# A change to a kernel

A Trainium2 kernel in raw Bass. Each change is traced through the code before it is run; then its result is given, and at the end why.

## The inputs

From the reference program:

~~~python
kernel_name = 'mk_gnn_resnorm_d4_gnn_r64_02f18a'
~~~

The reference program's inputs, by name, type and shape:

~~~text
x: float32 [100000, 64]
src: int32 [50000]
dst: int32 [50000]
edge_attr_32: float32 [50000, 32]
edge_attr_64: float32 [50000, 64]
edge_type_10: int32 [50000]
L0_gnn_W1: float32 [64, 128]
L0_gnn_b1: float32 [128]
L0_gnn_W2: float32 [128, 64]
L0_gnn_b2: float32 [64]
L1_gnn_W_out: float32 [64, 64]
L1_gnn_b_out: float32 [64]
L1_gnn_attn_w: float32 [128]
L1_gnn_res_W: float32 [64, 64]
L1_gnn_res_b: float32 [64]
L2_gnn_relation_weight: float32 [10, 64, 64]
L2_gnn_res_fc_w: float32 [64, 64]
L2_gnn_res_fc2_w: float32 [64, 64]
L3_gnn_mW1: float32 [160, 128]
L3_gnn_mb1: float32 [128]
L3_gnn_mW2: float32 [128, 64]
L3_gnn_mb2: float32 [64]
L3_gnn_uW1: float32 [128, 128]
L3_gnn_ub1: float32 [128]
L3_gnn_uW2: float32 [128, 64]
L3_gnn_ub2: float32 [64]
~~~

## The kernel

This version passes the check below. Parts that the changes do not touch are left out, as marked.

~~~python
from contextlib import ExitStack
import concourse.bass as bass
from concourse import mybir
F32 = mybir.dt.float32
BF16 = mybir.dt.bfloat16
FP16 = mybir.dt.float16
I32 = mybir.dt.int32
ALU = mybir.AluOpType
ACT = mybir.ActivationFunctionType
AX_X = mybir.AxisListType.X
P = 128
NODES = 100000
# ... lines 13 to 16 left out
RELS = 10
# ... lines 18 to 23 left out
EDGE_BLOCK = TILES * P
# ... lines 25 to 27 left out
DEEP = 4
assert BLOCKS % 2 == 0
assert NODE_BLOCKS == EDGE_BLOCKS and NODE_TAIL * ROWS == NODES % NODE_BLOCK
CHUNKS = -(-EDGE_BLOCKS * TILES // P)
# ... lines 32 to 59 left out
    def done(self, at):
        return self.part(at, self.step)
# ... lines 62 to 69 left out
    def done(self, at):
        return at.i * self.step + (self.base[at.k] + self.step)
# ... lines 72 to 110 left out
def build(nc, ctx, ins, out):
# ... lines 112 to 166 left out
    with ExitStack() as c:
# ... lines 168 to 175 left out
        turned = [pb(c, f"turned{k}", [P, CHUNKS * P]) for k in range(3)]
# ... lines 177 to 186 left out
        rows_turned = sem("index_rows_turned")
# ... lines 188 to 202 left out
        with nc.Block() as block:
# ... lines 204 to 250 left out
            def _(pe):
                pe.wait_ge(ident_set, 2)
                pe.wait_ge(prep, 5)
                for a in range(3):
                    for k in range(CHUNKS):
                        last = nc.tensor.transpose(turned[a][:, k * P:(k + 1) * P], rows_f[:, a, k, :], ident[:, :])
# ... lines 257 to 262 left out
            def _(dve):
# ... lines 264 to 273 left out
                nc.vector.tensor_tensor(same_f[:, :, :], dst_rows[:, :, :], next_rows[:, :, :], ALU.is_equal).then_inc(prep, 1)
# ... lines 275 to 282 left out
                nc.vector.tensor_copy(src_idx[:, :], turned[0][:, :]).then_inc(prep, 1)
                nc.vector.tensor_copy(put_idx[:, :], turned[2][:, :]).then_inc(prep, 1)
                nc.vector.tensor_scalar(real[:, :], turned[1][:, :], float(NODES), None, ALU.is_lt).then_inc(prep, 1)
                nc.vector.tensor_copy(dst_raw[:, :], turned[1][:, :]).then_inc(prep, 1)
                dve.wait_ge(prep, 9)
                nc.vector.tensor_tensor(dst_idx[:, :], turned[1][:, :], real[:, :], ALU.mult).then_inc(prep, 1)
# ... lines 289 to 292 left out
    with ExitStack() as c:
# ... lines 294 to 314 left out
        with nc.Block() as block:
# ... lines 316 to 319 left out
            def _(dve):
# ... lines 321 to 332 left out
                def one_hot(t, h, before):
                    if before is not None:
                        dve.wait_ge(counted[h], before)
                    nc.vector.tensor_scalar(is_part[:, h], number_h[:, 0:P], part_f[:, bass.ds(t, 1)], None,
                                            ALU.is_equal).then_inc(hot[h], 1)
                    nc.vector.tensor_scalar(is_col[:, h], number_h[:, :], col_f[:, bass.ds(t, 1)], None,
                                            ALU.is_equal).then_inc(hot[h], 1)
# ... lines 340 to 387 left out
        for at in last_blocks():
# ... lines 389 to 484 left out
    class Rows:
        def __init__(self, c, source, sides):
# ... lines 487 to 494 left out
            self.turned, self.staged = sig.get("rows_turned"), sig.get("staged")
# ... lines 496 to 505 left out
        def gather(self, pool, at):
            pool.wait_ge(self.index_staged[at], self.index_staged.done(at))
            if (at - DEEP).exists:
                pool.wait_ge(self.turned[at - DEEP], self.turned.done(at - DEEP))
# ... lines 510 to 547 left out
    def sum_phase(source):
        with ExitStack() as c:
# ... lines 550 to 553 left out
            rows_t = [pb(c, f"es_rows_t{h}", [D, EDGE_BLOCK]) for h in range(2)]
            back_t = [pb(c, f"es_back_t{h}", [P, TILES, D]) for h in range(2)]
            loaded = sig.landing("edges_loaded", 16)
            gathered, turned, staged, scattered = io.gathered, io.turned, io.staged, io.scattered
            scanned, turned_back = sig.get("scanned"), sig.get("turned_back")
            start_set = sem(f"start_set_{source.name}")
            with nc.Block() as block:
# ... lines 561 to 572 left out
                def _(pe):
                    def turn(at):
# ... lines 575 to 578 left out
                        for t in range(TILES):
                            last = nc.tensor.transpose(rows_t[at.h][:, t * P:(t + 1) * P], io.rows[:, at.k, t, :], ident[:, :])
                        last.then_inc(turned[at], 1)
# ... lines 582 to 591 left out
                def _(dve):
                    nc.vector.memset(start[:, :], 0.0).then_inc(start_set, 1)
                    dve.wait_ge(start_set, 1)
                    def sum_up(at):
                        dve.wait_ge(turned[at], turned.done(at))
# ... lines 597 to 603 left out
                        nc.vector.tensor_tensor_scan(scan[:, at.h, :], same[:, at.k, :], rows_t[at.h][:, :], carry,
# ... lines 605 to 613 left out
                    over_blocks(act, (stage, 1))
            sig.end_phase()
    def attention_phase(source, relations):
        with ExitStack() as c:
            io = Rows(c, source, 2)
            same = sb(c, "ea_same", [P, DEEP, EDGE_BLOCK], BF16)
            low = sb(c, "ea_low", [P, 2, EDGE_BLOCK], BF16)
            rows_s = sb(c, "ea_rows_s", [P, DEEP, EDGE_BLOCK])
            peak = sb(c, "ea_peak", [P, 2, EDGE_BLOCK + 1])
            fall = sb(c, "ea_fall", [P, 2, EDGE_BLOCK])
            fell = sb(c, "ea_fell", [P, 2, EDGE_BLOCK])
            below = sb(c, "ea_below", [P, 2, EDGE_BLOCK])
            decay = sb(c, "ea_decay", [P, 2, EDGE_BLOCK])
            weight = sb(c, "ea_weight", [D, 2, EDGE_BLOCK])
            terms = sb(c, "ea_terms", [P, 2, EDGE_BLOCK])
            scan = sb(c, "ea_scan", [P, 2, EDGE_BLOCK])
            guard = sb(c, "ea_guard", [P, 2, TILES])
            share = sb(c, "ea_share", [P, 2, TILES])
            start = sb(c, "ea_start", [P, 2])
            rows_t = [pb(c, f"ea_rows_t{h}", [P, EDGE_BLOCK]) for h in range(2)]
            proj_t = [pb(c, f"ea_proj_t{h}", [P, EDGE_BLOCK]) for h in range(2)]
            score_t = [pb(c, f"ea_score_t{h}", [P, EDGE_BLOCK]) for h in range(2)]
            back_t = [pb(c, f"ea_back_t{h}", [P, TILES, P]) for h in range(2)]
            loaded = sig.landing("edges_loaded", 16 * (4 if relations else 1))
            gathered, turned, staged, scattered = io.gathered, io.turned, io.staged, io.scattered
            copied = sig.get("rows_copied")
            projected = sig.get("projected", RELS if relations else 1)
            scored, lowered, peaked, peak_kept = sig.get("scored"), sig.get("lowered"), sig.get("peaked"), sig.get("peak_kept")
            falls, fallen, belows = sig.get("falls"), sig.get("fallen"), sig.get("belows")
            decayed, weighed, termed = sig.get("decayed"), sig.get("weighed", 2), sig.get("termed")
            scanned, turned_back = sig.get("scanned"), sig.get("turned_back")
            guarded, shared, activated = sig.get("guarded"), sig.get("shared"), sig.get("activated")
            start_set = sem(f"start_set_{source.name}")
            if relations:
                masked = sb(c, "ea_masked", [P, RELS, EDGE_BLOCK])
                kind = sb(c, "ea_kind", [P, 2, EDGE_BLOCK], I32)
                feats = sb(c, "ea_feats", [P, 2, TILES, P])
                bent = sb(c, "ea_bent", [D, 2, EDGE_BLOCK])
                pair = sb(c, "ea_pair", [D, 2, EDGE_BLOCK])
                masks_made, paired = sig.get("masks_made", RELS), sig.get("paired")
                zeros_set = sem("feature_zeros_set")
                value = rows_s
            else:
                score_s = sb(c, "ea_score_s", [P, 2, EDGE_BLOCK])
                value = sb(c, "ea_value", [P, DEEP, EDGE_BLOCK])
                valued = sig.get("valued")
            with nc.Block() as block:
                @block.sync
                def _(sp):
                    if relations:
                        sp.wait_ge(zeros_set, 1)
                    def load(at):
                        if (at - DEEP).exists:
                            sp.wait_ge(lowered[at - DEEP], lowered.done(at - DEEP))
                            sp.sem_inc(sp_passed, 1)
                        sp.dma_start(same[:, at.k, :], edge_flags(at, P)).then_inc(loaded[at], 16)
                        if not relations:
                            return
                        if (at - 2).exists:
                            sp.wait_ge(masks_made[at - 2], masks_made.done(at - 2))
                            sp.sem_inc(sp_passed, 1)
                            sp.wait_ge(projected[at - 2], projected.done(at - 2))
                            sp.sem_inc(sp_passed, 1)
                        moves = edge_features(ins["edge_attr_64"], at, lambda p, t: feats[p, at.h, t, D:P])
                        types = ins["edge_type_10"]
                        if at.is_last:
                            left = EDGES - (BLOCKS - 1) * EDGE_BLOCK
                            moves.append((kind[:, at.h, 0:left], types[EDGES - left:EDGES].partition_broadcast(P)))
                        else:
                            moves.append((kind[:, at.h, :],
                                          types[bass.ds(at.times(EDGE_BLOCK), EDGE_BLOCK)].partition_broadcast(P)))
                        for to, of in moves:
                            sp.dma_start(to, of).then_inc(loaded[at], 16)
                    over_blocks(sp, (load, 0))
                @block.gpsimd
                def _(pool):
                    io.run(pool, 5 if relations else 4)
                @block.tensor
                def _(pe):
                    def turn(at):
# ... lines 694 to 699 stand in the diff
                        last.then_inc(turned[at], 1)
                    def project_relations(at):
                        pe.wait_ge(loaded[at], loaded.done(at))
                        if (at - 2).exists:
                            pe.wait_ge(paired[at - 2], paired.done(at - 2))
                        for t in range(TILES):
                            nc.tensor.matmul(proj_t[at.h][:, t * P:(t + 1) * P], feats[:, at.h, t, :], ident[:, :],
                                             start=(t == 0), stop=False, skip_group_check=True)
                        for r in range(RELS):
                            pe.wait_ge(masks_made[at], masks_made.part(at, r + 1))
                            nc.tensor.matmul(proj_t[at.h][:, :], rel2[:, r, :], masked[:, r, :], start=False,
                                             stop=(r == RELS - 1), skip_group_check=True).then_inc(projected[at], 1)
                    def project(at):
                        pe.wait_ge(copied[at], copied.done(at))
                        if (at - 2).exists:
                            pe.wait_ge(valued[at - 2], valued.done(at - 2))
                        nc.tensor.matmul(proj_t[at.h][:, :], w_out2[:, :], rows_s[:, at.k, :], start=True,
                                         stop=True).then_inc(projected[at], 1)
                    def score_relations(at):
                        pe.wait_ge(paired[at], paired.done(at))
                        if (at - 2).exists:
                            pe.wait_ge(belows[at - 2], belows.done(at - 2))
                        nc.tensor.matmul(score_t[at.h][:, :], ones[0:D, :], pair[:, at.h, :], start=True,
                                         stop=True).then_inc(scored[at], 1)
                    def score(at):
                        pe.wait_ge(valued[at], valued.done(at))
                        if (at - 2).exists:
                            pe.wait_ge(activated[at - 2], activated.done(at - 2))
                        nc.tensor.matmul(score_t[at.h][:, :], attn_all[:, :], value[:, at.k, :], start=True,
                                         stop=True).then_inc(scored[at], 1)
                    def turn_back(at):
                        pe.wait_ge(scanned[at], scanned.done(at))
                        if (at - 2).exists:
                            pe.wait_ge(staged[at - 2], staged.done(at - 2))
                        pe.sem_inc(pe_passed, 1)
                        for t in range(TILES):
                            last = nc.tensor.transpose(back_t[at.h][:, t, :], scan[:, at.h, t * P:(t + 1) * P], ident[:, :])
                        last.then_inc(turned_back[at], 1)
                    if relations:
                        over_blocks(pe, (turn, 0), (turn_back, 4), (score_relations, 2), (project_relations, 1))
                    else:
                        over_blocks(pe, (turn_back, 3), (project, 1), (turn, 0), (score, 1))
                @block.scalar
                def _(act):
                    def copy_rows(at):
# ... lines 745 to 751 stand in the diff
                        nc.scalar.activation(rows_s[:, at.k, :], rows_t[at.h][:, :], ACT.Copy).then_inc(copied[at], 1)
                    def bend(at):
                        act.wait_ge(projected[at], projected.done(at))
                        if (at - 2).exists:
                            act.wait_ge(paired[at - 2], paired.done(at - 2))
                        nc.scalar.activation(bent[:, at.h, :], proj_t[at.h][D:P, :], ACT.Tanh).then_inc(activated[at], 1)
                    def add_bias(at):
                        act.wait_ge(projected[at], projected.done(at))
                        if (at - DEEP).exists:
                            act.wait_ge(termed[at - DEEP], termed.done(at - DEEP))
                        nc.scalar.activation(value[:, at.k, :], proj_t[at.h][:, :], ACT.Identity,
                                             bias=b_out2[:, 0:1]).then_inc(valued[at], 1)
                    def gelu(at):
                        act.wait_ge(scored[at], scored.done(at))
                        if (at - 2).exists:
                            act.wait_ge(belows[at - 2], belows.done(at - 2))
                        nc.scalar.activation(score_s[:, at.h, :], score_t[at.h][:, :], ACT.Gelu).then_inc(activated[at], 1)
                    def weigh(at):
                        act.wait_ge(fallen[at], fallen.done(at))
                        if (at - 2).exists:
                            act.wait_ge(scanned[at - 2], scanned.done(at - 2))
                        nc.scalar.activation(decay[:, at.h, :], fell[:, at.h, :], ACT.Exp).then_inc(decayed[at], 1)
                        act.wait_ge(belows[at], belows.done(at))
                        if (at - 2).exists:
                            act.wait_ge(termed[at - 2], termed.done(at - 2))
                        nc.scalar.activation(weight[:, at.h, :], below[0:D, at.h, :], ACT.Exp).then_inc(weighed[at], 1)
                        nc.scalar.activation(terms[D:P, at.h, :], below[D:P, at.h, :], ACT.Exp).then_inc(weighed[at], 1)
                    if relations:
                        over_blocks(act, (bend, 2), (weigh, 3), (copy_rows, 0))
                    else:
                        over_blocks(act, (weigh, 2), (add_bias, 1), (copy_rows, 0), (gelu, 1))
                @block.vector
                def _(dve):
                    nc.vector.memset(start[:, 0:1], LOW).then_inc(start_set, 1)
                    nc.vector.memset(start[:, 1:2], 0.0).then_inc(start_set, 1)
                    if relations:
# ... lines 788 to 800 stand in the diff
                        if (at - 2).exists:
                            dve.wait_ge(scored[at - 2], scored.done(at - 2))
                        nc.vector.tensor_tensor(pair[:, at.h, :], proj_t[at.h][0:D, :], bent[:, at.h, :],
                                                ALU.mult).then_inc(paired[at], 1)
                    def carry_peak(at):
                        dve.wait_ge(loaded[at], loaded.done(at))
                        if (at - 2).exists:
                            dve.wait_ge(falls[at - 2], falls.done(at - 2))
                        nc.vector.tensor_scalar(low[:, at.h, :], same[:, at.k, :], -1.0, -LOW, ALU.add,
                                                ALU.mult).then_inc(lowered[at], 1)
                        carried = start[:, 0:1]
                        if (at - 1).exists:
                            dve.wait_ge(peaked[at - 1], peaked.done(at - 1))
                            carried = peak[:, 1 - at.h, EDGE_BLOCK:EDGE_BLOCK + 1]
                        if (at - 2).exists:
                            dve.wait_ge(fallen[at - 2], fallen.done(at - 2))
                            dve.wait_ge(belows[at - 2], belows.done(at - 2))
                            dve.wait_ge(peak_kept[at - 1], peak_kept.done(at - 1))
                        nc.vector.tensor_copy(peak[:, at.h, 0:1], carried).then_inc(peak_kept[at], 1)
                    def scores_of(at):
                        return score_t[at.h][:, :] if relations else score_s[:, at.h, :]
                    def raise_peak(at):
                        if relations:
                            dve.wait_ge(scored[at], scored.done(at))
                        else:
                            dve.wait_ge(activated[at], activated.done(at))
                        dve.wait_ge(lowered[at], lowered.done(at))
                        dve.wait_ge(peak_kept[at], peak_kept.done(at))
                        nc.vector.tensor_tensor_scan(peak[:, at.h, 1:EDGE_BLOCK + 1], low[:, at.h, :], scores_of(at),
                                                     peak[:, at.h, 0:1], ALU.add, ALU.max).then_inc(peaked[at], 1)
                    def soften(at):
                        dve.wait_ge(peaked[at], peaked.done(at))
                        nc.vector.tensor_tensor(fall[:, at.h, :], peak[:, at.h, 0:EDGE_BLOCK], low[:, at.h, :],
                                                ALU.add).then_inc(falls[at], 1)
                        if (at - 2).exists:
                            dve.wait_ge(weighed[at - 2], weighed.done(at - 2))
                        nc.vector.tensor_tensor(below[:, at.h, :], scores_of(at), peak[:, at.h, 1:EDGE_BLOCK + 1],
                                                ALU.subtract).then_inc(belows[at], 1)
                        dve.wait_ge(falls[at], falls.done(at))
                        if (at - 2).exists:
                            dve.wait_ge(decayed[at - 2], decayed.done(at - 2))
                        nc.vector.tensor_tensor(fell[:, at.h, :], fall[:, at.h, :], peak[:, at.h, 1:EDGE_BLOCK + 1],
                                                ALU.subtract).then_inc(fallen[at], 1)
                    def weigh_values(at):
                        dve.wait_ge(weighed[at], weighed.done(at))
                        dve.wait_ge(decayed[at], decayed.done(at))
                        if (at - 2).exists:
                            dve.wait_ge(scanned[at - 2], scanned.done(at - 2))
                        nc.vector.tensor_tensor(terms[0:D, at.h, :], weight[:, at.h, :], value[0:D, at.k, :],
                                                ALU.mult).then_inc(termed[at], 1)
                    def sum_up(at):
                        dve.wait_ge(termed[at], termed.done(at))
                        carried = start[:, 1:2]
                        if (at - 1).exists:
                            dve.wait_ge(scanned[at - 1], scanned.done(at - 1))
                            carried = scan[:, 1 - at.h, EDGE_BLOCK - 1:EDGE_BLOCK]
                        if (at - 2).exists:
                            dve.wait_ge(turned_back[at - 2], turned_back.done(at - 2))
                        nc.vector.tensor_tensor_scan(scan[:, at.h, :], decay[:, at.h, :], terms[:, at.h, :], carried,
                                                     ALU.mult, ALU.add).then_inc(scanned[at], 1)
                    def guard_sums(at):
                        dve.wait_ge(turned_back[at], turned_back.done(at))
                        if (at - 2).exists:
                            dve.wait_ge(shared[at - 2], shared.done(at - 2))
                        nc.vector.tensor_scalar(guard[:, at.h, :], back_t[at.h][:, :, D], 1e-20, None,
                                                ALU.max).then_inc(guarded[at], 1)
                    def invert_sums(at):
                        dve.wait_ge(guarded[at], guarded.done(at))
                        if (at - 2).exists:
                            dve.wait_ge(staged[at - 2], staged.done(at - 2))
                        nc.vector.reciprocal(share[:, at.h, :], guard[:, at.h, :]).then_inc(shared[at], 1)
                    def share_out(at):
                        dve.wait_ge(shared[at], shared.done(at))
                        if (at - DEEP).exists:
                            dve.wait_ge(scattered[at - DEEP], scattered.done(at - DEEP))
                        nc.vector.tensor_tensor(io.back[:, at.k], back_t[at.h][:, :, 0:D],
                                                share[:, at.h, :].unsqueeze(2).to_broadcast([P, TILES, D]),
                                                ALU.mult).then_inc(staged[at], 1)
                    if relations:
                        over_blocks(dve, (pair_up, 2), (carry_peak, 2), (mask, 1), (guard_sums, 4), (raise_peak, 2),
# ... lines 881 to 885 left out
    def message_phase(source):
        with ExitStack() as c:
# ... lines 888 to 890 left out
            rows_s = sb(c, "em_rows_s", [P, 2, EDGE_BLOCK])
# ... lines 892 to 896 left out
            rows_t = [pb(c, f"em_rows_t{h}", [P, EDGE_BLOCK]) for h in range(2)]
# ... lines 898 to 902 left out
            gathered, turned, staged, scattered = io.gathered, io.turned, io.staged, io.scattered
            feats_copied, copied = sig.get("feats_copied"), sig.get("rows_copied")
# ... lines 905 to 908 left out
            with nc.Block() as block:
                @block.sync
                def _(sp):
                    def load(at):
                        if (at - DEEP).exists:
                            sp.wait_ge(scanned[at - DEEP], scanned.done(at - DEEP))
                            sp.sem_inc(sp_passed, 1)
                            sp.wait_ge(turned[at - DEEP], turned.done(at - DEEP))
# ... lines 917 to 925 left out
                def _(pe):
                    def turn(at):
# ... lines 928 to 934 left out
                        if (at - 2).exists:
                            pe.wait_ge(copied[at - 2], copied.done(at - 2))
                        pe.sem_inc(pe_passed, 1)
                        for t in range(TILES):
                            last = nc.tensor.transpose(rows_t[at.h][:, t * P:(t + 1) * P], io.rows[:, at.k, t, :], ident[:, :])
                        last.then_inc(turned[at], 1)
                    def hide(at):
                        pe.wait_ge(copied[at], copied.done(at))
# ... lines 943 to 945 left out
                        nc.tensor.matmul(hidden_t[at.h][:, :], m_w1[:, :], rows_s[:, at.h, :], start=True, stop=False)
# ... lines 947 to 963 left out
                def _(act):
                    def copy_rows(at):
                        act.wait_ge(turned[at], turned.done(at))
# ... lines 967 to 969 left out
                        nc.scalar.activation(rows_s[:, at.h, :], rows_t[at.h][:, :], ACT.Copy).then_inc(copied[at], 1)
# ... lines 971 to 1003 left out
    def gcn_phase():
        with ExitStack() as c:
# ... lines 1006 to 1019 left out
            turned, copied = sig.get("rows_turned"), sig.get("rows_copied")
            projected, activated, scored = sig.get("projected"), sig.get("activated"), sig.get("scored")
            out_copied, turned_back, ready = sig.get("staged"), sig.get("turned_back"), sig.get("node_result")
            with nc.Block() as block:
# ... lines 1024 to 1042 left out
                def _(dve):
                    def unite(at):
                        dve.wait_ge(added[at], added.done(at))
                        if (at - 2).exists:
                            dve.wait_ge(turned[at - 2], turned.done(at - 2))
# ... lines 1048 to 1055 left out
                def _(pe):
                    def turn(at):
                        pe.wait_ge(united[at], united.done(at))
                        if (at - 2).exists:
                            pe.wait_ge(copied[at - 2], copied.done(at - 2))
# ... lines 1061 to 1064 left out
                        last.then_inc(turned[at], 1)
                    def hide(at):
                        pe.wait_ge(copied[at], copied.done(at))
# ... lines 1068 to 1092 left out
                def _(act):
                    def copy(at):
                        act.wait_ge(turned[at], turned.done(at))
                        if (at - 2).exists:
                            act.wait_ge(projected[at - 2], projected.done(at - 2))
                        nc.scalar.activation(unit_s[:, at.h, :], unit_t[at.h][:, :], ACT.Copy).then_inc(copied[at], 1)
# ... lines 1099 to 1177 left out
    def attention_norm_phase():
        with ExitStack() as c:
# ... lines 1180 to 1189 left out
            turned, copied, projected = sig.get("rows_turned"), sig.get("rows_copied"), sig.get("projected")
            norm = Norm(c, scalar_sums=True)
            with nc.Block() as block:
                @block.sync
                def _(sp):
                    def load(at):
                        if (at - DEEP).exists:
                            sp.wait_ge(added[at - DEEP], added.done(at - DEEP))
                            sp.sem_inc(sp_passed, 1)
                            sp.wait_ge(turned[at - DEEP], turned.done(at - DEEP))
# ... lines 1200 to 1217 left out
                def _(pe):
                    def turn(at):
                        pe.wait_ge(loaded[at], loaded.done(at))
                        if (at - 2).exists:
                            pe.wait_ge(copied[at - 2], copied.done(at - 2))
# ... lines 1223 to 1226 left out
                        last.then_inc(turned[at], 1)
                    def project(at):
                        pe.wait_ge(copied[at], copied.done(at))
# ... lines 1230 to 1237 left out
                def _(act):
                    def copy(at):
                        act.wait_ge(turned[at], turned.done(at))
                        if (at - 2).exists:
                            act.wait_ge(projected[at - 2], projected.done(at - 2))
                        nc.scalar.activation(own_s[:, at.h, :], own_t[at.h][:, :], ACT.Copy).then_inc(copied[at], 1)
# ... lines 1244 to 1267 left out
    def relation_norm_phase():
        with ExitStack() as c:
# ... lines 1270 to 1281 left out
            turned, copied, projected = sig.get("rows_turned"), sig.get("rows_copied"), sig.get("projected")
            slighted, leaked, multiplied = sig.get("activated"), sig.get("node_result"), sig.get("node_biased")
            norm = Norm(c, scalar_sums=True)
            with nc.Block() as block:
# ... lines 1286 to 1299 left out
                def _(pool):
                    def mix(at):
                        pool.wait_ge(loaded[at], loaded.done(at))
                        if (at - 2).exists:
                            pool.wait_ge(turned[at - 2], turned.done(at - 2))
# ... lines 1305 to 1308 left out
                def _(pe):
                    def turn(at):
                        pe.wait_ge(added[at], added.done(at))
                        pe.wait_ge(multiplied[at], multiplied.done(at))
                        if (at - 2).exists:
                            pe.wait_ge(copied[at - 2], copied.done(at - 2))
# ... lines 1315 to 1317 left out
                        last.then_inc(turned[at], 1)
                    def write(at):
                        pe.wait_ge(copied[at], copied.done(at))
# ... lines 1321 to 1328 left out
                def _(act):
                    def copy(at):
                        act.wait_ge(turned[at], turned.done(at))
                        if (at - 2).exists:
                            act.wait_ge(projected[at - 2], projected.done(at - 2))
                        nc.scalar.activation(mixed_s[:, at.h], mixed_t[at.h][:, :, :], ACT.Copy).then_inc(copied[at], 1)
# ... lines 1335 to 1373 left out
    def update_norm_phase():
        with ExitStack() as c:
# ... lines 1376 to 1385 left out
            turned, copied, projected = sig.get("rows_turned", 2), sig.get("rows_copied", 2), sig.get("projected")
            activated, written = sig.get("activated"), sig.get("scored")
            norm = Norm(c)
            with nc.Block() as block:
                @block.sync
                def _(sp):
                    def load(at):
                        if (at - DEEP).exists:
                            sp.wait_ge(turned[at - DEEP], turned.done(at - DEEP))
# ... lines 1395 to 1410 left out
                def _(pe):
                    def turn(at):
                        pe.wait_ge(loaded[at], loaded.done(at))
                        for k in range(2):
                            if (at - 1).exists:
                                pe.wait_ge(copied[at - 1], copied.part(at - 1, k + 1))
# ... lines 1417 to 1419 left out
                            last.then_inc(turned[at], 1)
                    def hide(at):
                        pe.wait_ge(copied[at], copied.done(at))
# ... lines 1423 to 1438 left out
                def _(act):
                    def copy(at):
                        if (at - 2).exists:
                            act.wait_ge(projected[at - 2], projected.done(at - 2))
                        for k in range(2):
                            act.wait_ge(turned[at], turned.part(at, k + 1))
                            nc.scalar.activation(pair_s[:, at.h, k * 512:(k + 1) * 512], pair_t[k][:, :], ACT.Copy).then_inc(copied[at], 1)
# ... lines 1446 to 1480 left out
    attention_phase(x1_table, relations=False)
    attention_norm_phase()
    attention_phase(x2_table, relations=True)
# ... lines 1484 to 1505 left out
~~~

## The check

Each version is built for the chip and then run in the instruction-level simulator with its race detector on. The run must end, and the outputs must be finite and agree with the reference within bounds. A version can fail by a data race, a semaphore race, a deadlock, NaN or inf, wrong values, a read of memory that it has not written, or a refusal by the build. The simulator fills memory that was never written with NaN and refuses most reads of bytes that still belong to an earlier tile. The race detector takes semaphore waits and drains, with what follows from them, as order. Queue order serves between TensorE's matmuls and transposes, except in the row-tile case below; on another engine it does not order a compute instruction's write after an earlier compute instruction's read, whatever the distance. It also counts as data races, when nothing orders them, two engines on one PSUM bank and 32-partition quadrant, reads included; two matmuls from different row tiles of one tiling mode into one bank and quadrant; and two Pool instructions in which different Q7 cores both read or both write the same 16 partitions, the cores being counted from each operand's start partition. A wait on an engine's compute instruction covers its earlier compute instructions. Most reads of SBUF or PSUM bytes last written under another tensor's name are refused, padding included.

## Change 1, to the kernel above

~~~diff
--- before.py
+++ after.py
@@ -694,6 +694,8 @@
                         pe.wait_ge(gathered[at], gathered.done(at))
                         if (at - 2).exists:
                             pe.wait_ge(copied[at - 2], copied.done(at - 2))
+                            if relations:
+                                pe.wait_ge(masks_made[at - 2], masks_made.done(at - 2))
                         pe.sem_inc(pe_passed, 1)
                         for t in range(TILES):
                             last = nc.tensor.transpose(rows_t[at.h][:, t * P:(t + 1) * P], io.rows[:, at.k, t, :], ident[:, :])
@@ -745,7 +747,6 @@
                         act.wait_ge(turned[at], turned.done(at))
                         if (at - DEEP).exists:
                             if relations:
-                                act.wait_ge(masks_made[at - DEEP], masks_made.done(at - DEEP))
                                 act.wait_ge(termed[at - DEEP], termed.done(at - DEEP))
                             else:
                                 act.wait_ge(projected[at - DEEP], projected.done(at - DEEP))
@@ -788,13 +789,13 @@
                         nc.vector.memset(feats[:, :, :, :], 0.0).then_inc(zeros_set, 1)
                     dve.wait_ge(start_set, 2)
                     def mask(at):
-                        dve.wait_ge(copied[at], copied.done(at))
+                        dve.wait_ge(turned[at], turned.done(at))
                         dve.wait_ge(loaded[at], loaded.done(at))
                         for r in range(RELS):
                             if (at - 1).exists:
                                 dve.wait_ge(projected[at - 1], projected.part(at - 1, r + 1))
                             nc.vector.scalar_tensor_tensor(out=masked[:, r, :], in0=kind[:, at.h, :], scalar=float(r),
-                                                           in1=rows_s[:, at.k, :], op0=ALU.is_equal,
+                                                           in1=rows_t[at.h][:, :], op0=ALU.is_equal,
                                                            op1=ALU.mult).then_inc(masks_made[at], 1)
                     def pair_up(at):
                         dve.wait_ge(activated[at], activated.done(at))
~~~

### Trace

1. The diff, hunk by hunk, all in `attention_phase`.
- Hunk 1, TensorE `turn`: with `relations`, adds a wait on `masks_made[at - 2]` before the transposes into PSUM `rows_t[at.h]`.
- Hunk 2, ScalarE `copy_rows`: drops the wait on `masks_made[at - DEEP]` before the write of SBUF `rows_s[:, at.k, :]`.
- Hunk 3, VectorE `mask`: the first wait moves from `copied[at]` to `turned[at]`; `in1` moves from `rows_s[:, at.k, :]` (SBUF) to `rows_t[at.h][:, :]` (PSUM). `mask` is scheduled only under `if relations`, so the first call, `relations=False`, runs as before.

2. Is the new operand legal? The `scalar_tensor_tensor` has `in0=kind[:, at.h, :]` in SBUF, an immediate `scalar=float(r)`, `in1=rows_t[at.h][:, :]` in PSUM, and `out=masked[:, r, :]` in SBUF. The Trainium skill, "PSUM — Partial Sum Buffer", allows VectorE reads of PSUM and at most one tensor input from PSUM. This instruction has exactly one. The shapes are `[P, EDGE_BLOCK]` on both sides, starting at partition 0. Legal.

3. Are the bytes written before the read? `turn` writes `rows_t[at.h][:, t * P:(t + 1) * P]` for t in `range(TILES)`, and `EDGE_BLOCK = TILES * P`, so all columns are covered under the name `ea_rows_t{h}`. `last.then_inc(turned[at], 1)` sits on the last transpose, and a wait on an engine's compute instruction covers its earlier compute instructions. `dve.wait_ge(turned[at], turned.done(at))` therefore orders the read after the write. `rows_s` was an `ACT.Copy` of the same tile, so `masked` keeps its values.

4. Can `turn` overwrite `rows_t` while `mask` still reads it? Blocks 0, 2, 4 share one half and blocks 1, 3, 5 the other. For block 2, `turn` waits on `copied[0]` and now on `masks_made.done(0)`. `masks_made` has step `RELS` = 10, one increment per r, so `done` needs all ten reads of block 0. Blocks 0 and 1 have no earlier reader. A middle block and the last follow the same pattern. The added line closes this.

5. Does the added wait form a cycle? TensorE runs `(turn, 0)`, `(turn_back, 4)`, `(score_relations, 2)`, `(project_relations, 1)`. Reading the numbers as lags, trip i issues turn(i) first and project_relations(i-1) last. turn(i) needs mask(i-2), which needs `turned[i-2]`, `loaded[i-2]` and `projected[i-3]`. turn(i-2) and project_relations(i-3) both belong to trip i-2, ahead of turn(i). project_relations(i-2), in trip i-1, already waits on `masks_made.part(at, r + 1)` up to r = 9 for that block, so in the steady state TensorE has seen the count before turn(i). The body of `over_blocks` is left out. On the printed order the wait blocks on nothing new.

6. Was the dropped ScalarE wait needed? It guarded `rows_s` slot `at.k` against the reads of mask(at - 4). `mask` no longer reads `rows_s`. The remaining reader, with `value = rows_s`, is `weigh_values`, and `act.wait_ge(termed[at - DEEP], ...)` stays. The read of `value[0:D, at.k, :]` also needs `copy_rows(at)` finished. The chain: `weighed[at]` is raised by `weigh` at lag 3, issued on ScalarE three trips after `copy_rows(at)` at lag 0, and a wait on it covers the earlier instruction. Ordered.

7. Who else reads `rows_t[at.h]`, and what orders the readers? `copy_rows` has `nc.scalar.activation(rows_s[:, at.k, :], rows_t[at.h][:, :], ACT.Copy)` after `act.wait_ge(turned[at], ...)`. `mask` now reads the same tile, all 128 partitions and all columns, after a wait on the same `turned[at]`.
- Block 0, ScalarE: `copy_rows(0)` waits only on `turned[0]`, since `at - DEEP` does not exist.
- Block 0, VectorE: `mask(0)` waits on `turned[0]` and `loaded[0]`; `at - 1` does not exist, so no `projected` wait. `loaded[0]` comes from DMAs whose only prior wait is `zeros_set`. `turned[0]` comes from `turn(0)`, which has no `copied` wait. Stages with lag 2 and more (`pair_up`, `carry_peak`, `raise_peak`) have issued nothing that waits on ScalarE before `mask(0)`.
- The reverse direction: `copy_rows(0)` waits on nothing from `masks_made`.

For block 0 the removed `dve.wait_ge(copied[at], ...)` was the only link from the copy to the mask. For a middle block i, `pair_up(i-1)` waits on `activated[i-1]` from `bend(i-1)`, issued after `copy_rows(i)` in ScalarE's order, which may order the pair there. For block 0 no `pair_up` precedes. The same skill page states that a ScalarE read and a VectorE read of one bank and quadrant at once raise `PSUM_COLLISION` and return wrong data, and the check counts two engines on one bank and quadrant as a race, reads included. The reads of `ea_rows_t0` by `copy_rows(0)` and by the first `scalar_tensor_tensor` of `mask(0)` are unordered.

8. Weighing. Operand legality, initialisation, reuse of `rows_t` and `rows_s`, and progress all close. The open fault is the unordered pair of PSUM reads in step 7, present on every schedule at block 0 of the `relations=True` call. Wrong values could only follow from it. The run should stop on a data race, a bank conflict between ScalarE and VectorE on `ea_rows_t0`.

Verdict before the run: it fails with a data race (chance of passing: 5 in 100).

### Result

The version failed with a data race.

~~~text
PsumBankConflict: PSUM bank conflict (core 0): DVE READ(ea_rows_t0_7) and the earlier Activation READ(ea_rows_t0_7) both use PSUM bank 0, partitions 0-31, and nothing orders them: the earlier instruction is Activation instruction #2962 and engine DVE is only synchronized with Activation instructions through #2961.
Prior Instruction I-9674 : ACT Activation wait:S[rows_turned]>=491 out=[dt.float32@ea_rows_s_7_set:[[2048, 128], [1, 512]]] in=[dt.float32@ea_rows_t0_7_set:[[512, 128], [1, 512]], 0, 1, 0] func=ActivationFunctionType.Copy  update:S[rows_copied]++1
Current Instruction I-9918 : DVE TensorScalarPtr wait:S[edges_loaded_0]>=1264 out=[dt.float32@ea_masked_7_set:[[5120, 128], [1, 512]]] in=[dt.int32@ea_kind_7_set:[[1024, 128], [1, 512]], 0, dt.float32@ea_rows_t0_7_set:[[512, 128], [1, 512]]] op0=AluOpType.is_equal reverse0=False op1=AluOpType.mult reverse1=False apply_transpose=False is_tensor_scalar_addr=False is_scalar_tensor_tensor=True is_tensor_tensor_scan=False negate_second_output=False  update:S[masks_made]++1
~~~

## Trying a fix

Step 7 found this fault: Activation I-9674 is `copy_rows` reading `ea_rows_t0_7`, and DVE I-9918 is a `mask` read of that tile. DVE is synchronized only through Activation #2961, one short of #2962, because hunk 3 replaced the `copied[at]` wait with `turned[at]`.

~~~diff
--- before.py
+++ after.py
@@ -790,5 +790,5 @@
                     dve.wait_ge(start_set, 2)
                     def mask(at):
-                        dve.wait_ge(turned[at], turned.done(at))
+                        dve.wait_ge(copied[at], copied.done(at))
                         dve.wait_ge(loaded[at], loaded.done(at))
                         for r in range(RELS):
~~~

The restored wait orders the reads of `mask` after the copy, and through it after the transposes. The next `copy_rows` on that half follows `turn`, which waits on `masks_made[at - 2]`, so the opposite order holds too. `mask` still reads `rows_t`. The remaining risk is a cycle, but `project_relations(at - 2)` already needs that mask count before `turn(at)` on the likely order of the left-out `over_blocks`. Chance of passing: 93 in 100.

The patched version passed the check.

The pass confirms that ordering the mask's read after the copy clears the conflict and that the run ends; the patched version was not run on a chip. The patch cures the fault. It gives up an early start of `mask` before the copy ends, but keeps the PSUM operand. The forecast's order for `over_blocks` rests on left-out lines, as it says. The moved `masks_made` wait was not tested alone, so its need is not proven.

## Why change 1 failed

The deciding rule stands in the message and in the Trainium skill, "PSUM — Partial Sum Buffer": two engines must not access one bank and quadrant at once, reads included. Before the change, `mask` read `rows_s` in SBUF after `copied[at]`. A chip would be harmed whenever the reads overlap: that page reports `PSUM_COLLISION`, status 1004 and mostly wrong read data (this kernel on a chip: not run).

The trace in hindsight. Step 7 decided it, by setting the readers of `rows_t[at.h]` against each other and not only against `turn`. Steps 5, 6 and 7 read the `over_blocks` numbers as lags, with its body left out; step 7 also rested on VectorE's stage list, whose end is left out. The message confirms the tile and the engines, and its waits fit block 0: the copy carries the `rows_turned` wait and the mask the `edges_loaded_0` wait, while in a later block of that slot the `termed` wait would stand directly before the copy and the `projected` wait directly before the mask. It leaves open whether `pair_up` orders middle blocks. The patched version keeps the PSUM operand, the added `masks_made[at - 2]` wait and the dropped ScalarE wait, so the conclusions of steps 2, 4, 5 and 6 hold under the check; the pass does not prove the order of stages that steps 5 and 6 assumed.

To carry over. When a change moves a read from an SBUF copy to the PSUM tile it was copied from, list every other engine that reads or writes the same bank and 32-partition quadrant, and find what orders its accesses against the new read; an order against the producer alone is not enough. Test the first block, where waits belonging to earlier blocks are absent.
